# Setup phase of the gated cross-attention kernel: staging of the Wq/Wk head quads and the Wv/Wo loads, with their semaphores

A Trainium2 kernel in raw Bass, reviewed for correctness before it was run.

## The reference

~~~python
import numpy as np
import jax
import jax.numpy as jnp
def _softmax(x, axis=-1):
    return jax.nn.softmax(x, axis=axis)
def _gelu(x):
    return jax.nn.gelu(x, approximate=True)
def _silu(x):
    return jax.nn.silu(x)
def _sigmoid(x):
    return jax.nn.sigmoid(x)
def _layernorm(x, axis=-1, eps=1e-05):
    m = jnp.mean(x, axis=axis, keepdims=True)
    v = jnp.var(x, axis=axis, keepdims=True)
    return (x - m) / jnp.sqrt(v + eps)
def _scatter_add(tgt, idx, src, axis=0):
    return tgt.at[idx].add(src)
def _segment_sum(src, seg, n):
    return jax.ops.segment_sum(src, seg, n)
kernel_name = 'mk_flamingo_gated_d1_seqx_r8_89dc6f'
def setup_inputs(seed: int=0):
    np.random.seed(seed)
    _w = jnp.asarray
    def _rec_inputs():
        import jax
        import jax.numpy as jnp
        _rk = jax.random.key(seed)
        x = -0.0003929 + 0.9999 * jax.random.normal(jax.random.fold_in(_rk, 1), (8, 100, 256), jnp.float32)
        _lenS = 100 - jax.random.randint(jax.random.fold_in(_rk, 7), (8,), 0, max(1, 100 // 4) + 1, jnp.int32)
        _lenS2 = 1444 - jax.random.randint(jax.random.fold_in(_rk, 8), (8,), 0, max(1, 1444 // 4) + 1, jnp.int32)
        _ctx_2048P = jax.random.normal(jax.random.fold_in(_rk, 11), (8, 16, 256), jnp.float32)
        _ctx_2048c = jax.random.dirichlet(jax.random.fold_in(_rk, 511), 0.3 * jnp.ones((16,), jnp.float32), (8, 1444))
        _ctx_2048t = jnp.einsum('bsk,bkd->bsd', _ctx_2048c, _ctx_2048P)
        _ctx_2048t = _ctx_2048t * jax.lax.rsqrt(jnp.mean(jnp.square(_ctx_2048t)) + 1e-12) * 0.953939
        ctx_2048 = 2.81802e-05 + 1.00001 * (_ctx_2048t + 0.3 * jax.random.normal(jax.random.fold_in(_rk, 611), (8, 1444, 256), jnp.float32))
        _g = jax.random.normal(jax.random.fold_in(_rk, 9001), (2, 1), jnp.float32)
        _g = jnp.sign(_g) * jnp.maximum(jnp.abs(_g), 1.0) + (_g == 0) * 1.0
        g_xattn = _g[0]
        g_ffn = _g[1]
        return (x, ctx_2048, g_xattn, g_ffn)
    x, ctx_2048, g_xattn, g_ffn = _rec_inputs()
    def _L0_xattn_setup():
        import jax, jax.numpy as jnp
        import numpy as np
        B, S, D = (8, 128, 256)
        H, HD = (16, 128)
        key = jax.random.key(seed)
        ks = jax.random.split(key, 6)
        fan_in = 1.0 / np.sqrt(D)
        return {'inputs_q': jax.random.normal(ks[0], (B, S, D), jnp.float32), 'inputs_kv': jax.random.normal(ks[1], (B, S, D), jnp.float32), 'Wq': jax.random.normal(ks[2], (D, H * HD), jnp.float32) * fan_in, 'Wk': jax.random.normal(ks[3], (D, H * HD), jnp.float32) * fan_in, 'Wv': jax.random.normal(ks[4], (D, H * HD), jnp.float32) * fan_in, 'Wo': jax.random.normal(ks[5], (H * HD, D), jnp.float32) * (1.0 / np.sqrt(H * HD))}
    _L0_xattn_all = _L0_xattn_setup()
    _L0_xattn_in = {k: v for k, v in _L0_xattn_all.items() if k in ('Wq', 'Wk', 'Wv', 'Wo')}
    del _L0_xattn_all
    def _L0_ffn_setup():
        import jax, jax.numpy as jnp
        import numpy as np
        TOP_K = 6
        CAP_FACTOR = 2
        def _shared_swiglu(x, wg, wu, wd):
            return jax.nn.silu(x @ wg.T) * (x @ wu.T) @ wd.T
        key = jax.random.key(seed)
        ks = jax.random.split(key, 8)
        B, S, D, E, F, FS = (4, 256, 256, 64, 176, 352)
        scale = jnp.float32(0.02)
        return {'hidden_states': jax.random.normal(ks[0], (B, S, D), jnp.float32), 'gate_w': jax.random.normal(ks[1], (E, D), jnp.float32) * scale, 'w_gate': jax.random.normal(ks[2], (E, F, D), jnp.float32) * scale, 'w_up': jax.random.normal(ks[3], (E, F, D), jnp.float32) * scale, 'w_down': jax.random.normal(ks[4], (E, D, F), jnp.float32) * scale, 'sh_gate': jax.random.normal(ks[5], (FS, D), jnp.float32) * scale, 'sh_up': jax.random.normal(ks[6], (FS, D), jnp.float32) * scale, 'sh_down': jax.random.normal(ks[7], (D, FS), jnp.float32) * scale}
    _L0_ffn_all = _L0_ffn_setup()
    _L0_ffn_in = {k: v for k, v in _L0_ffn_all.items() if k in ('gate_w', 'w_gate', 'w_up', 'w_down', 'sh_gate', 'sh_up', 'sh_down')}
    del _L0_ffn_all
    return {'x': x, 'ctx_2048': ctx_2048, 'g_xattn': g_xattn, 'g_ffn': g_ffn, 'L0_xattn_Wq': _L0_xattn_in['Wq'], 'L0_xattn_Wk': _L0_xattn_in['Wk'], 'L0_xattn_Wv': _L0_xattn_in['Wv'], 'L0_xattn_Wo': _L0_xattn_in['Wo'], 'L0_ffn_gate_w': _L0_ffn_in['gate_w'], 'L0_ffn_w_gate': _L0_ffn_in['w_gate'], 'L0_ffn_w_up': _L0_ffn_in['w_up'], 'L0_ffn_w_down': _L0_ffn_in['w_down'], 'L0_ffn_sh_gate': _L0_ffn_in['sh_gate'], 'L0_ffn_sh_up': _L0_ffn_in['sh_up'], 'L0_ffn_sh_down': _L0_ffn_in['sh_down']}
def reference(x, ctx_2048, g_xattn, g_ffn, L0_xattn_Wq, L0_xattn_Wk, L0_xattn_Wv, L0_xattn_Wo, L0_ffn_gate_w, L0_ffn_w_gate, L0_ffn_w_up, L0_ffn_w_down, L0_ffn_sh_gate, L0_ffn_sh_up, L0_ffn_sh_down):
    import jax
    import jax.numpy as jnp
    def _L0_xattn_ref(inputs_q, inputs_kv, Wq, Wk, Wv, Wo):
        import jax, jax.numpy as jnp
        import numpy as np
        B, S, D = (8, 128, 256)
        H, HD = (16, 128)
        b, sq, _ = inputs_q.shape
        skv = inputs_kv.shape[1]
        q = (inputs_q @ Wq).reshape(b, sq, H, HD) * (1.0 / np.sqrt(HD))
        k = (inputs_kv @ Wk).reshape(b, skv, H, HD)
        v = (inputs_kv @ Wv).reshape(b, skv, H, HD)
        scores = jnp.einsum('bqhd,bkhd->bhqk', q, k)
        attn = jax.nn.softmax(scores, axis=-1)
        ctx = jnp.einsum('bhqk,bkhd->bqhd', attn, v).reshape(b, sq, H * HD)
        return ctx @ Wo
    def _L0_ffn_ref(hidden_states, gate_w, w_gate, w_up, w_down, sh_gate, sh_up, sh_down):
        import jax, jax.numpy as jnp
        import numpy as np
        TOP_K = 6
        CAP_FACTOR = 2
        def _shared_swiglu(x, wg, wu, wd):
            return jax.nn.silu(x @ wg.T) * (x @ wu.T) @ wd.T
        B, S, D = hidden_states.shape
        E = gate_w.shape[0]
        x = hidden_states.reshape(-1, D)
        N = x.shape[0]
        A = N * TOP_K
        C = CAP_FACTOR * ((A + E - 1) // E)
        scores = jax.nn.softmax(x @ gate_w.T, axis=-1)
        topk_w, topk_idx = jax.lax.top_k(scores, TOP_K)
        topk_w = topk_w / (topk_w.sum(-1, keepdims=True) + 1e-20)
        flat_e = topk_idx.reshape(-1)
        flat_w = topk_w.reshape(-1)
        order = jnp.argsort(flat_e)
        se = flat_e[order]
        st = order // TOP_K
        sw = flat_w[order]
        counts = jnp.bincount(flat_e, length=E)
        offsets = jnp.cumsum(counts) - counts
        pos = jnp.arange(A) - offsets[se]
        valid = pos < C
        pos_c = jnp.minimum(pos, C - 1)
        buf = jnp.zeros((E, C, D), x.dtype).at[se, pos_c].add(jnp.where(valid[:, None], x[st], jnp.zeros((), x.dtype)))
        g = jnp.einsum('ecd,efd->ecf', buf, w_gate)
        u = jnp.einsum('ecd,efd->ecf', buf, w_up)
        eo = jnp.einsum('ecf,edf->ecd', jax.nn.silu(g) * u, w_down)
        gathered = eo[se, pos_c] * (sw * valid.astype(sw.dtype))[:, None]
        y = jnp.zeros_like(x).at[st].add(gathered).reshape(B, S, D)
        return y + _shared_swiglu(hidden_states, sh_gate, sh_up, sh_down)
    x = x + jnp.tanh(g_xattn[0]) * _L0_xattn_ref(_layernorm(x, axis=-1), ctx_2048, L0_xattn_Wq, L0_xattn_Wk, L0_xattn_Wv, L0_xattn_Wo)
    x = x + jnp.tanh(g_ffn[0]) * _L0_ffn_ref(_layernorm(x, axis=-1), L0_ffn_gate_w, L0_ffn_w_gate, L0_ffn_w_up, L0_ffn_w_down, L0_ffn_sh_gate, L0_ffn_sh_up, L0_ffn_sh_down)
    return x
_drawn_inputs = setup_inputs
def setup_inputs(seed=0):
    import zlib
    import numpy as np
    out = dict(_drawn_inputs(seed))
    spreads = {}
    factors = {'L0_ffn_gate_w': 8.0,
     'L0_ffn_w_gate': 8.0,
     'L0_ffn_w_up': 8.0,
     'L0_ffn_w_down': 8.0,
     'L0_ffn_sh_gate': 3.274,
     'L0_ffn_sh_up': 3.278,
     'L0_ffn_sh_down': 3.265}
    for name, (base, spread) in spreads.items():
        noise = np.random.default_rng([zlib.crc32(name.encode()), seed]).standard_normal(out[name].shape)
        drawn = base * np.exp(spread * noise) if base else spread * noise
        out[name] = jnp.asarray(drawn.astype(out[name].dtype))
    for name, factor in factors.items():
        out[name] = (out[name] * factor).astype(out[name].dtype)
    return out
~~~

## The kernel before

This version passed the check below.

Parts that the change does not touch are left out, as marked.

~~~python
from contextlib import ExitStack
import numpy as np
import concourse.bass as bass
from concourse import mybir
ALU = mybir.AluOpType
ACT = mybir.ActivationFunctionType
AX = mybir.AxisListType
F32 = mybir.dt.float32
F16 = mybir.dt.float16
BF16 = mybir.dt.bfloat16
U32 = mybir.dt.uint32
B, S, D = 8, 100, 256
H, HD = 16, 128
KV = 1444
DC = D // 128
KC = 12
KP = -(-KV // KC)
KLAST = KV - (KC - 1) * KP
KPAD = KC * KP
Q = H * S
TILES = -(-Q // 128)
TLAST = Q - (TILES - 1) * 128
PAIRS = B // 2
EPS = 1e-5
QSCALE = float(HD) ** -0.5
PSCALE = 16384.0
F16MAX = 65504.0
E, F, FS, TOPK = 64, 176, 352, 6
NTOK = B * S
CAP = 2 * -(-NTOK * TOPK // E)
SC = 2
SP_ = CAP // SC
FP = 88
FC = F // FP
FSC = FS // FP
SHARED_UP = (5, 6, 4)
DUMP = E * CAP
SUMP = 95
assert (NTOK + CAP) % SUMP == 0 and DUMP == 128 * SP_
RW = D + 1 + E
UN = 8
STEPS = 2 * TILES
GROUPS = [(0, 1), (2, 3), (4, 5), (6, 7), (8, 9), (10, 11, 12)]
NG = len(GROUPS)
def tile_rows(t):
    return TLAST if t % TILES == TILES - 1 else 128
def group_of(t):
    return min((t % TILES) // 2, NG - 1)
def group_width(g):
    return sum(tile_rows(t) for t in GROUPS[g])
AHEAD = 3
Q_AFTER = {n: AHEAD + n for n in range(H // 2 - AHEAD)}
AHEAD_EARLY = {26: [(0, 0)], 27: [(1, 0), (1, 1)]}
AHEAD_LATE = {26: [(0, 1)], 28: [(2, 0), (2, 1)]}
TBANKS = KC // 4
def t_fills(s):
    return [("T", s - 1, k) for k in range(TBANKS)] if 1 <= s <= STEPS else []
def q_fills(s):
    return [("q", Q_AFTER[s], c) for c in range(DC)] if s in Q_AFTER else []
def ahead_fills(s, late):
    return [("ahead", hp, c) for hp, c in (AHEAD_LATE if late else AHEAD_EARLY).get(s, [])]
FILL = {}
for _s in range(STEPS + 3):
    for _f in t_fills(_s) + q_fills(_s) + ahead_fills(_s, False) + ahead_fills(_s, True):
        FILL[_f] = len(FILL)
FILLS = len(FILL)
N_AT = {3 + n // 2: [n - n % 2, n - n % 2 + 1] for n in range(H)}
def n_fills(s, first):
    return [("N", h, 0) for h in N_AT.get(s, [])] if first else []
FIRST_FILL = {}
for _s in range(STEPS + 3):
# ... lines 72 to 75 left out
PV = {}
# ... lines 77 to 85 left out
Y_STEP = {16: 0, 28: 1}
ALL_STEPS = STEPS + 3
ROUTE_AT = {0: 16, 1: 1}
ROUTE_STAGES = 12
LINKS = {0: 2, 1: 2, 6: 4, 7: 5, 8: 2, 10: 5, 11: 7}
BATCH_LINKS = sum(LINKS.values())
def links_before(stage):
    return sum(n for at, n in LINKS.items() if at < stage)
def routing_at(step, first):
    out = []
    for j, start in ROUTE_AT.items():
        if 0 <= step - start < ROUTE_STAGES and not (j == 1 and first):
            out.append((-1 if j == 1 else 0, step - start))
    return out
XFILLS = PAIRS
assert XFILLS == 4 and H % 4 == 0
SETUP_FILLS = H + XFILLS
FIRST_FILLS = SETUP_FILLS + AHEAD * DC
LATER_FILLS = FIRST_FILLS + len(FIRST_FILL) - FILLS
assert SETUP_FILLS % 2 == 0 and AHEAD * DC % 2 == 0
def fill_number(f, i, first):
    if first:
        return FIRST_FILLS + FIRST_FILL[f], FIRST_FILL[f] % 2
    return LATER_FILLS + i * FILLS + FILL[f], FILL[f] % 2
QUADS = H // 4
PIECES = 10
def gated_cross_attention_moe(nc, x, ctx_rows, ctx_cols, wq_t, wk_t, wv_t, wo, g_xattn, g_ffn, gate_t,
                              egu_t, ed_t, sg_t, su_t, sd_t, out):
    xn_rows = nc.dram_tensor("xn_rows", [DUMP + NTOK * TOPK, RW], F32, kind="Internal").ap()
    moe_sum = [nc.dram_tensor(f"moe_sum{n}", [NTOK + CAP, D], F32, kind="Internal").ap() for n in range(2)]
    x1_rows = nc.dram_tensor("x1_rows", [B, S, D], F32, kind="Internal").ap()
    xnt_cols = nc.dram_tensor("xnt_cols", [128, DC, NTOK], F32, kind="Internal").ap()
    stack = ExitStack()
    with stack:
        def sb(where, name, shape, dt=F32):
            return where.enter_context(nc.sbuf_tensor(name, shape, dt))
        def sem(name):
            return stack.enter_context(nc.semaphore(name))
        ps = stack.enter_context(nc.psum_tensor("ps", [128, 8, 512], F32))
        scores = ps[:, 0:3, :].rearrange("p a n -> p (a n)")
        stage = ps[:, 3:5, :]
        setup_bank = ps[:, 3:7, :]
        acc = ps[:, 5:7, :]
        yps = ps[:, 7, :]
        row_ps = yps[:, D:D + DC * S]
        logit_ps = yps[:, D:D + E]
        pos_ps = yps[:, D + 2 * E:D + 3 * E]
        ident = sb(stack, "ident", [128, 128])
        gates = sb(stack, "gates", [128, 4])
        stats = sb(stack, "stats", [128, B, 6])
# ... lines 136 to 149 left out
        KS = 4
# ... lines 151 to 186 left out
        x_norm = sb(setup, "x_norm", [128, B, D])
        w_raw = sb(setup, "w_raw", [128, 2, 2, 4, D])
        setup.close()
        wv_raw = n_hi[:].bitcast(F32).rearrange("p h c d -> p h (c d)")
        wo_raw = n_lo[:].bitcast(F32).rearrange("p h c d -> p h (c d)")
        probs = sb(attn, "probs", [128, 2, KPAD])
        pt_hi = [sb(attn, f"pt_hi{n}", [128, KC, group_width(4 + n)], F16) for n in range(2)]
# ... lines 194 to 210 left out
        NW = 4
# ... lines 212 to 217 left out
        xe = sb(ffn, "xe", [SP_, UN, SC, D + 1 + UN])
        xet_hi = sb(ffn, "xet_hi", [128, 2, DC, CAP], F16)
        xet_lo = sb(ffn, "xet_lo", [128, 2, DC, CAP], BF16)
        act = sb(ffn, "act", [FP, 2, FC, CAP])
        hid = sb(ffn, "hid", [FP, 2, FC, CAP])
        hid_hi = sb(ffn, "hid_hi", [FP, 2, FC, CAP], F16)
        hid_lo = sb(ffn, "hid_lo", [FP, 2, FC, CAP], BF16)
        eo = sb(ffn, "eo", [SP_, 2, SC, D])
        back = sb(ffn, "back", [128, 2, B, D])
        ffn.close()
        s_x, s_g, s_ident = sem("s_x"), sem("s_g"), sem("s_ident")
        s_dve, s_pool = sem("s_dve"), sem("s_pool")
        s_var, s_std, s_xnorm, s_tanh = sem("s_var"), sem("s_std"), sem("s_xnorm"), sem("s_tanh")
        s_w = [sem("s_w0"), sem("s_w1")]
        s_wused, s_wn = sem("s_wused"), sem("s_wn")
        s_full, s_hi, s_free = sem("s_full"), sem("s_hi"), sem("s_free")
        s_twobanks, s_part = sem("s_twobanks"), sem("s_part")
        s_scores, s_max, s_exp, s_inv, s_norm = (sem(n) for n in ("s_scores", "s_max", "s_exp", "s_inv", "s_norm"))
        s_accfull, s_uhi, s_accfree = sem("s_accfull"), sem("s_uhi"), sem("s_accfree")
        s_yfull, s_yfree = sem("s_yfull"), sem("s_yfree")
        s_yst = [sem("s_yst0"), sem("s_yst1")]
        s_raw = [sem("s_raw0"), sem("s_raw1")]
        s_split = sem("s_split")
        s_pads, s_seen = sem("s_pads"), sem("s_seen")
        s_z, s_zero = sem("s_z"), sem("s_zero")
        s_xin = [sem("s_xin0"), sem("s_xin1")]
        s_res, s_gw, s_fw, s_xnt = sem("s_res"), sem("s_gw"), sem("s_fw"), sem("s_xnt")
        s_row, s_rowps, s_rowt, s_rowst = sem("s_row"), sem("s_rowps"), sem("s_rowt"), sem("s_rowst")
        s_logit, s_nmx, s_ex, s_pos, s_slot, s_scat = (sem(n) for n in ("s_logit", "s_nmx", "s_ex", "s_pos", "s_slot", "s_scat"))
        s_shsplit, s_lasthi = sem("s_shsplit"), sem("s_lasthi")
        s_moments, s_scale = sem("s_moments"), sem("s_scale")
        s_route = sem("s_route")
        s_dseen, s_lseen = sem("s_dseen"), sem("s_lseen")
        s_const = sem("s_const")
        s_shup, s_shact, s_shh, s_shdown, s_shout = (sem(n) for n in ("s_shup", "s_shact", "s_shh", "s_shdown", "s_shout"))
        s_we = [sem(f"s_we{n}") for n in range(4)]
        s_xe = [sem(f"s_xe{n}") for n in range(UN)]
        s_guhi, s_wdhi, s_gulo, s_wlo = sem("s_guhi"), sem("s_wdhi"), sem("s_gulo"), sem("s_wlo")
        s_xt, s_xhi, s_xlo = sem("s_xt"), sem("s_xhi"), sem("s_xlo")
        s_up, s_act, s_hid, s_hhi, s_hlo, s_down, s_eo = (sem(n) for n in ("s_up", "s_act", "s_hid", "s_hhi", "s_hlo", "s_down", "s_eo"))
        s_add = [sem("s_add0"), sem("s_add1")]
        s_back = [sem("s_back0"), sem("s_back1")]
        s_out, s_fin = sem("s_out"), sem("s_fin")
        xr = x.rearrange("b s d -> s b d")
        heads4 = lambda w, n: w[bass.ds(n * 4 * HD, 4 * HD), :].rearrange("(h p) d -> p h d", p=HD)
        block = stack.enter_context(nc.Block())
        @block.sync
        def _(sp):
            sp.dma_start(x_in[0:S, :, :], xr).then_inc(s_x, 16)
            sp.dma_start(gates[:, 0:1], g_xattn.partition_broadcast(128)).then_inc(s_g, 16)
            sp.dma_start(gates[:, 1:2], g_ffn.partition_broadcast(128)).then_inc(s_g, 16)
            def weights(n):
                if n >= 2:
                    sp.wait_ge(s_wused, n - 1)
                sp.dma_start(w_raw[:, n % 2, 0], heads4(wq_t, n)).then_inc(s_w[n % 2], 16)
                sp.dma_start(w_raw[:, n % 2, 1], heads4(wk_t, n)).then_inc(s_w[n % 2], 16)
            def context(n, fresh, pieces=range(PIECES)):
                for k in pieces:
                    if not (fresh and k < 2):
                        sp.wait_ge(s_split, n * PIECES + k - 1)
                    dst = raw[:, k % 2]
                    if k < 4:
                        c, half = k // 2, k % 2
                        sp.dma_start(dst, ctx_cols[bass.ds(n, 1), c * 128:(c + 1) * 128, half * (KV // 2):(half + 1) * (KV // 2)]
                                     .rearrange("o p n -> (o p) n")).then_inc(s_raw[k % 2], 16)
                    else:
                        c = 2 * (k - 4)
                        dst = dst[:, 0:2 * D].rearrange("p (c d) -> p c d", c=2)
                        src = ctx_rows[bass.ds(n, 1), :, :].rearrange("o n d -> (o n) d")
                        if c + 2 < KC:
                            sp.dma_start(dst[0:KP], src[c * KP:(c + 2) * KP, :].rearrange("(c p) d -> p c d", p=KP)).then_inc(s_raw[k % 2], 16)
                        else:
                            sp.dma_start(dst[0:KP, 0], src[c * KP:(c + 1) * KP, :]).then_inc(s_raw[k % 2], 16)
                            sp.dma_start(dst[0:KLAST, 1], src[(c + 1) * KP:KV, :]).then_inc(s_raw[k % 2], 16)
            weights(0)
            context(0, True, [0])
            weights(1)
            context(0, True, [1, 2, 3])
            for n in range(2, QUADS):
                weights(n)
                context(0, False, [n + 2])
            sp.dma_start(wv_raw, wv_t.rearrange("(h p) d -> p h d", p=HD)).then_inc(s_wn, 16)
            context(0, False, [QUADS + 2, QUADS + 3])
            sp.dma_start(wo_raw, wo.rearrange("(h p) d -> p h d", p=HD)).then_inc(s_wn, 16)
            context(0, False, range(QUADS + 4, PIECES))
            context(1, False)
            sp.wait_ge(s_z, 2)
            groups = xn_rows[0:DUMP].rearrange("(p r) d -> p r d", p=128)
            sp.dma_start(groups[:, :, 0:D], row[:, 0:1, 0:D].to_broadcast([128, SP_, D])).then_inc(s_zero, 16)
            sp.dma_start(groups[:, :, D + 1:RW], row[:, 0:1, 0:E].to_broadcast([128, SP_, E])).then_inc(s_zero, 16)
            sp.dma_start(xn_rows[0:DUMP, D:D + 1].rearrange("(p r) d -> p (r d)", p=E), empty.bitcast(F32), allow_slow_non_contiguous=True).then_inc(s_zero, 16)
            for n in range(2):
                sp.dma_start(moe_sum[n].rearrange("(p r) d -> p r d", p=SUMP),
                             row[0:SUMP, 0:1, 0:D].to_broadcast([SUMP, (NTOK + CAP) // SUMP, D])).then_inc(s_zero, 16)
            sp.dma_start(gate_w[:], gate_t.rearrange("(c p) e -> p c e", p=128)).then_inc(s_gw, 16)
            for j in range(2):
                sp.dma_start(x1_pair[0:S, j], x[j]).then_inc(s_xin[j], 16)
            with sp.Fori(1, PAIRS) as i:
                for j in range(2):
                    context(2 * i + j, False)
                    sp.wait_ge(s_yst[j], 16 * i)
                    sp.sem_inc(s_lseen, 1)
                    sp.wait_ge(s_row, 2 * i + j - 1)
                    sp.sem_inc(s_lseen, 1)
                    sp.dma_start(x1_pair[0:S, j], x[bass.ds(2 * i + j, 1)].rearrange("o s d -> (o s) d")).then_inc(s_xin[j], 16)
            sp.wait_ge(s_free, fill_number(("q", H // 2 - 1, DC - 1), PAIRS - 1, False)[0] + 1)
            sp.dma_start(sgu[:, 0], sg_t.rearrange("(c p) f -> p c f", p=128)).then_inc(s_fw, 16)
            sp.dma_start(sgu[:, 1], su_t.rearrange("(c p) f -> p c f", p=128)).then_inc(s_fw, 16)
            sp.dma_start(shd[:], sd_t.rearrange("(c p) d -> p c d", p=FP)).then_inc(s_fw, 16)
            sp.wait_ge(s_rowst, 16 * (B - 1))
            sp.dma_start(xnt[:, :, 0:(B - 1) * S], xnt_cols[:, :, 0:(B - 1) * S]).then_inc(s_xnt, 16)
            sp.wait_ge(s_yfree, B + 1)
            def expert_weights(e, k, fresh):
                if not fresh:
                    sp.wait_ge(s_wlo, e - NW + 1)
                one = lambda w: w[bass.ds(e, 1)]
                sp.dma_start(wgu[:, k], one(egu_t).rearrange("o p c f -> (o p) c f")).then_inc(s_we[k], 16)
                sp.dma_start(wd[:, k], one(ed_t).rearrange("o p c d -> (o p) c d")).then_inc(s_we[k], 16)
            def expert_rows(e, k, turn, adds, fresh):
                if not fresh:
                    sp.wait_ge(s_add[k % 2], adds)
                src = xn_rows[bass.ds(e * CAP, CAP), :].rearrange("(c p) d -> p c d", p=SP_)
                sp.dma_start(xe[:, k, :, 0:D + 1], src[:, :, 0:D + 1]).then_inc(s_xe[k], 16)
                sp.dma_start(xe[:, k, :, D + 1:D + 1 + UN],
                             xn_rows[bass.ds(e * CAP, CAP), bass.ds(D + 1 + turn * UN, UN)].rearrange("(c p) d -> p c d", p=SP_)).then_inc(s_xe[k], 16)
            for e in range(NW):
                expert_weights(e, e, True)
            for k in range(2):
# ... lines 346 to 358 left out
            for n in range(2):
                sp.wait_ge(s_add[n], 16 * SC * (E // 2))
                for half in range(2):
                    sp.dma_start(back[0:S, n, half * (B // 2):(half + 1) * (B // 2)],
                                 moe_sum[n][half * (NTOK // 2):(half + 1) * (NTOK // 2), :].rearrange("(b s) d -> s b d", s=S)).then_inc(s_back[n], 16)
            for half in range(2):
                bs = slice(half * (B // 2), (half + 1) * (B // 2))
                sp.wait_ge(s_fin, half + 1)
                sp.dma_start(out[bs].rearrange("b s d -> s b d"), result[0:S, bs]).then_inc(s_out, 16)
            sp.wait_ge(s_out, 32)
        @block.gpsimd
        def _(pool):
            link = [0]
            def chain(ins):
                link[0] += 1
                ins.then_inc(s_pool, 1)
                pool.wait_ge(s_pool, link[0])
            chain(nc.gpsimd.memset(ident[:], 0.0))
            nc.gpsimd.affine_select(out=ident[:], in_=ident[:], compare_op=ALU.not_equal, fill=1.0, base=0,
                                    pattern=[[-1, 128]], channel_multiplier=1).then_inc(s_ident, 1)
            nc.gpsimd.memset(row[:, 0], 0.0).then_inc(s_z, 1)
# ... lines 380 to 382 left out
            def split(n, j, s_base):
                for k in range(PIECES):
                    loads = 16 * (n * (PIECES // 2 + (k % 2)) + k // 2 + 1) + (16 if k == PIECES - 1 else 0)
                    pool.wait_ge(s_raw[k % 2], loads)
                    pool.sem_inc(s_seen, 1)
                    if k < 4:
                        c, half = k // 2, k % 2
                        cols = slice(half * (KV // 2), (half + 1) * (KV // 2))
                        parts = [(raw[:, k % 2], ct_hi[:, j, c, cols], ct_lo[:, j, c, cols])]
                    else:
# ... lines 393 to 400 left out
                    last.then_inc(s_pool, 1)
                    pool.wait_ge(s_pool, s_base + n * PIECES + k + 1)
                    for src, hi, lo in parts:
                        last = nc.gpsimd.tensor_tensor(lo, src, hi, ALU.subtract)
# ... lines 405 to 433 left out
            link[0] += 1
            pool.wait_ge(s_pool, s_base + 2 * PIECES + 1)
            nc.gpsimd.affine_select(out=tri[:], in_=tri[:], compare_op=ALU.is_gt, fill=0.0, base=0,
                                    pattern=[[1, S]], channel_multiplier=-1).then_inc(s_const, 1)
# ... lines 438 to 448 left out
            store_transposed(B - 2)
            link[0] = s_base + 1 + B * PIECES
            pool.wait_ge(s_fw, 48)
            chain(nc.gpsimd.tensor_scalar(sgu_hi[:], sgu[:], F16MAX, -F16MAX, ALU.min, ALU.max))
# ... lines 453 to 474 left out
        def _(sc):
# ... lines 476 to 479 left out
            nc.scalar.activation(gates[:, 2:4], gates[:, 0:2], ACT.Tanh).then_inc(s_tanh, 1)
            def high(n, dst, src, scale=1.0):
                sc.wait_ge(s_full, n + 1)
                nc.scalar.activation(dst, src, ACT.Copy, scale=scale).then_inc(s_hi, 1)
            with sc.Fori(0, H // 4) as i:
                for k in range(4):
                    high(4 * i + k, m_hi[:, bass.ds(4 * i + k, 1)].rearrange("p o c d -> p (o c d)"), setup_bank[:, k, :])
            for u in range(XFILLS):
                high(H + u, xt_hi[:, :, u * 2 * S:(u + 1) * 2 * S], setup_bank[:, u, 0:DC * 2 * S].rearrange("p (c t) -> p c t", c=DC))
            def q_high(n, hp, c, bank):
                high(n, q_hi[:, c, :, hp * 2 * S:(hp + 1) * 2 * S].rearrange("p j (h s) -> p j h s", h=2),
                     stage[:, bank, 0:4 * S].rearrange("p (h j s) -> p j h s", h=2, j=2))
            for hp in range(AHEAD):
                for c in range(DC):
                    q_high(SETUP_FILLS + hp * DC + c, hp, c, (hp * DC + c) % 2)
            def route(b, stage_no, dst=row_t):
                if stage_no == 2:
                    sc.wait_ge(s_rowps, b + 1)
                    if not isinstance(b, int) or 0 < b < B - 1:
                        sc.wait_ge(s_rowst, 16 * b)
                    nc.scalar.activation(dst, row_ps.rearrange("p (c t) -> p c t", c=DC), ACT.Copy).then_inc(s_rowt, 1)
                elif stage_no == 5:
                    sc.wait_ge(s_nmx, b + 1)
# ... lines 503 to 566 left out
            def expert_out(e, k, adds):
# ... lines 568 to 571 left out
                for h in range(SC):
                    ins = nc.scalar.activation(eo[:, k2, h], (ps[0:SP_, 2], yps[0:SP_])[k2][:, h * D:(h + 1) * D], ACT.Copy,
                                               scale=xe[:, k, h, D + 1 + k:D + 2 + k])
                ins.then_inc(s_eo, 1)
# ... lines 576 to 611 left out
        def _(dve):
# ... lines 613 to 626 left out
            nc.vector.tensor_scalar(rstd[0:S], mean_var[0:S, :, 1], EPS, None, ALU.add).then_inc(s_var, 1)
            def low(n, dst, src, hi):
                dve.wait_ge(s_hi, n + 1)
                nc.vector.tensor_tensor(dst, src, hi, ALU.subtract).then_inc(s_free, 1)
            for h in range(H):
                low(h, m_lo[:, h].rearrange("p c d -> p (c d)"), setup_bank[:, h % 4, :], m_hi[:, h].rearrange("p c d -> p (c d)"))
                if h == 0:
                    dve.wait_ge(s_std, 1)
# ... lines 635 to 639 left out
            for u in range(XFILLS):
                cols = slice(u * 2 * S, (u + 1) * 2 * S)
                low(H + u, xt_lo[:, :, cols], setup_bank[:, u, 0:DC * 2 * S].rearrange("p (c t) -> p c t", c=DC), xt_hi[:, :, cols])
            nc.vector.memset(probs[:, :, KV:KPAD], 0.0).then_inc(s_pads, 1)
            dve.wait_ge(s_tanh, 1)
            def q_low(n, hp, c, bank):
                part = lambda q: q[:, c, :, hp * 2 * S:(hp + 1) * 2 * S].rearrange("p j (h s) -> p j h s", h=2)
                low(n, part(q_lo), stage[:, bank, 0:4 * S].rearrange("p (h j s) -> p j h s", h=2, j=2), part(q_hi))
            for hp in range(AHEAD):
# ... lines 649 to 714 left out
            def pair(i, first, last):
                def fill_lo(f):
# ... lines 717 to 722 left out
                    else:
                        _, t, k = f
                        m = tile_rows(t)
                        off = 128 * (t % TILES - GROUPS[group_of(t)][0])
                        part = lambda p: p[group_of(t) % 2][0:KP, 4 * k:4 * k + 4, off:off + m]
                        low(n, part(pt_lo), src[0:KP, :].rearrange("p (c q) -> p c q", c=4)[:, :, 0:m], part(pt_hi))
                for s in range(ALL_STEPS):
# ... lines 730 to 762 left out
                    if s in Y_STEP:
                        j = Y_STEP[s]
                        dve.wait_ge(s_yfull, 2 * i + j + 1)
                        dve.wait_ge(s_xin[j], 16 * (i + 1))
                        nc.vector.scalar_tensor_tensor(out=x1_pair[0:S, j], in0=yps[0:S, 0:D], scalar=gates[0:S, 2:3], in1=x1_pair[0:S, j],
                                                       op0=ALU.mult, op1=ALU.add).then_inc(s_yfree, 1)
                    for j, stage_no in routing_at(s, first):
# ... lines 770 to 780 left out
            def shared_hidden(u):
                half, fc = divmod(u, FSC)
                dve.wait_ge(s_shact, u + 1)
                nc.vector.tensor_tensor(sh_h[:, fc, half * (NTOK // 2):(half + 1) * (NTOK // 2)], sh_act[:, u % 3],
                                        ps[0:FP, SHARED_UP[u % 3], 0:NTOK // 2], ALU.mult).then_inc(s_shh, 1)
            for stage_no in (0, 1, 4):
# ... lines 787 to 822 left out
                    if not (last and k == UN - 1):
                        rows_low(e + 1, (k + 1) % 2)
                    if not (last and k >= UN - 2):
                        up_low(e + 2, (k + 2) % NW)
                    hidden(e, k2)
                    if not (last and k >= UN - 2):
                        down_low(e + 2, (k + 2) % NW)
                    hidden_low(e, k2)
            rows_low(0, 0)
            turn(0, True, False)
            with dve.Fori(1, E // UN - 1) as i:
                turn(i, False, False)
            turn(E // UN - 1, False, True)
            dve.wait_ge(s_back[0], 32)
            chain(nc.vector.scalar_tensor_tensor(out=x1[0:S], in0=back[0:S, 0], scalar=gates[0:S, 3:4], in1=x1[0:S],
                                                 op0=ALU.mult, op1=ALU.add))
            dve.wait_ge(s_back[1], 32)
            for half in range(2):
                bs = slice(half * (B // 2), (half + 1) * (B // 2))
                nc.vector.scalar_tensor_tensor(out=result[0:S, bs], in0=back[0:S, 1, bs], scalar=gates[0:S, 3:4], in1=x1[0:S, bs],
                                               op0=ALU.mult, op1=ALU.add).then_inc(s_fin, 1)
        @block.tensor
        def _(pe):
            def take(n):
                pe.wait_ge(s_free, n - 1)
            def products(dst, pairs, first=True, last=True):
                steps = [(l, r) for lh, ll, rh, rl in pairs for l, r in ((lh, rh), (lh, rl), (ll, rh))]
                for n, (l, r) in enumerate(steps):
                    ins = nc.tensor.matmul(dst, l, r, start=first and n == 0, stop=last and n == len(steps) - 1)
                return ins
            def transposes(src, n, bank, s_done):
                for c in range(DC):
                    for j in range(2):
                        col = (c * 2 + j) * S
                        ins = nc.tensor.transpose(bank[:, col:col + S], src[0:S, 2 * n + j, c * 128:(c + 1) * 128], ident[0:S, 0:S])
                ins.then_inc(s_done, 1)
            pe.wait_ge(s_ident, 1)
            for i in range(QUADS // 2):
                for k in range(2):
                    pe.wait_ge(s_w[k], 32 * (i + 1))
                    for h in range(4):
                        if i or k:
                            pe.wait_ge(s_free, (2 * i + k) * 4 + h - 3)
                        for c in range(DC):
                            ins = nc.tensor.matmul(setup_bank[:, h, c * D:(c + 1) * D], w_raw[:, k, 0, h, c * 128:(c + 1) * 128],
                                                   w_raw[:, k, 1, h, :], start=True, stop=True)
                        ins.then_inc(s_full, 1)
                    nc.tensor.transpose(yps[:, 0:128], ident[:], ident[:]).then_inc(s_wused, 1)
            for u in range(XFILLS):
                pe.wait_ge(s_xnorm, 2 * u + 2)
                pe.wait_ge(s_free, H + u - 3)
                transposes(x_norm, u, setup_bank[:, u], s_full)
            pe.wait_ge(s_pads, 1)
            def q_fill(n, bank, pair_no, hp, c):
                take(n)
                for h in range(2):
                    dst = stage[:, bank, h * 2 * S:(h + 1) * 2 * S]
                    cols = slice(c * 128, (c + 1) * 128)
                    toks = bass.ds(pair_no * 2 * S, 2 * S)
                    ins = products(dst, [(m_hi[:, 2 * hp + h, k, cols], m_lo[:, 2 * hp + h, k, cols], xt_hi[:, k, toks], xt_lo[:, k, toks])
                                         for k in range(DC)])
                ins.then_inc(s_full, 1)
            for hp in range(AHEAD):
                for c in range(DC):
                    q_fill(SETUP_FILLS + hp * DC + c, (hp * DC + c) % 2, 0, hp, c)
            def route(b, stage_no, j, rows=row_t):
                if stage_no == 2:
                    if not (isinstance(b, int) and b == 0):
                        pe.wait_ge(s_slot, b)
                    pe.wait_ge(s_row, b + 1)
                    for c in range(DC):
                        ins = nc.tensor.transpose(row_ps[:, c * S:(c + 1) * S], row[0:S, j, c * 128:(c + 1) * 128], ident[0:S, 0:S])
                    ins.then_inc(s_rowps, 1)
                elif stage_no == 3:
                    pe.wait_ge(s_gw, 16)
                    pe.wait_ge(s_rowt, b + 1)
                    for c in range(DC):
                        ins = nc.tensor.matmul(logit_ps[0:S], rows[:, c], gate_w[:, c, :], start=c == 0, stop=c == DC - 1)
                    ins.then_inc(s_logit, 1)
                elif stage_no == 9:
                    pe.wait_ge(s_route, b * BATCH_LINKS + links_before(9))
                    nc.tensor.matmul(pos_ps[0:S], ones[0:S, :], seen[0:S], start=True, stop=False)
                    nc.tensor.matmul(pos_ps[0:S], tri[0:S, :], mask[0:S], start=False, stop=True).then_inc(s_pos, 1)
            def pair(i, first, last):
                def fill(f):
                    kind, hp, c = f
                    n, bank = fill_number(f, i, first)
                    if kind == "T":
                        t_fill(n, bank, hp, c)
                    elif kind == "N":
                        pe.wait_ge(s_wn, 32)
                        take(n)
                        for d in range(DC):
                            ins = nc.tensor.matmul(stage[:, bank, d * D:(d + 1) * D], wv_raw[:, hp, d * 128:(d + 1) * 128], wo_raw[:, hp, :],
                                                   start=True, stop=True)
                        ins.then_inc(s_full, 1)
                    else:
                        q_fill(n, bank, i + (kind == "ahead"), hp, c)
                def t_fill(n, bank, t, k):
                    if k == 0:
                        pe.wait_ge(s_norm, i * STEPS + t + 1)
                    take(n)
                    for c in range(4):
                        ins = nc.tensor.transpose(stage[0:KP, bank, c * 128:(c + 1) * 128],
                                                  probs[:, t % 2, (4 * k + c) * KP:(4 * k + c + 1) * KP], ident[:])
                    ins.then_inc(s_full, 1)
                def weighted_sum(j, g, c0, c1):
                    w = group_width(g)
                    if c0 == 0:
                        pe.wait_ge(s_accfree, i * 2 * NG * DC + (j * NG + g) * DC + 1)
                        pe.wait_ge(s_free, fill_number(("T", j * TILES + GROUPS[g][-1], TBANKS - 1), i, first)[0] + 1)
                        if g == 0:
                            pe.wait_ge(s_split, (2 * i + j + 1) * PIECES)
                    for c in range(c0, c1):
                        for d in range(DC):
                            cols = slice(d * 128, (d + 1) * 128)
                            ins = products(acc[:, d, 0:w], [(c_hi[0:KP, j, c, cols], c_lo[0:KP, j, c, cols],
                                                             pt_hi[g % 2][0:KP, c, 0:w], pt_lo[g % 2][0:KP, c, 0:w])],
                                           first=c == 0, last=c == KC - 1)
                            if c == KC - 1:
                                ins.then_inc(s_accfull, 1)
                for s in range(ALL_STEPS):
                    fills = t_fills(s)
                    if s < STEPS:
                        j, t = divmod(s, TILES)
                        m = tile_rows(s)
                        if t == 0:
                            pe.wait_ge(s_split, (2 * i + j) * PIECES + 4)
                        hp = min(((s + 1) * 128 - 1) // (2 * S), H // 2 - 1)
                        if s == 0:
                            pe.wait_ge(s_free, FIRST_FILLS if first else LATER_FILLS + i * FILLS)
                        elif AHEAD <= hp and s < TILES:
                            pe.wait_ge(s_free, fill_number(("q", hp, DC - 1), i, first)[0] + 1)
                        pe.wait_ge(s_exp, i * STEPS + s + 1)
# ... lines 957 to 995 left out
                    if s in Y_STEP:
                        j = Y_STEP[s]
                        pe.wait_ge(s_accfree, i * 2 * NG * DC + (j + 1) * NG * DC + 1)
                        pe.wait_ge(s_yfree, 2 * i + j + 1)
                        ins = products(yps[0:S, 0:D], [(ut_hi[:, c, h * S:(h + 1) * S], ut_lo[:, c, h * S:(h + 1) * S],
                                                        n_hi[:, h, c, :], n_lo[:, h, c, :]) for h in range(H) for c in range(DC)])
                        ins.then_inc(s_yfull, 1)
# ... lines 1003 to 1008 left out
            def shared_up(u):
                half, fc = divmod(u, FSC)
                toks = slice(half * (NTOK // 2), (half + 1) * (NTOK // 2))
                cols = slice(fc * FP, (fc + 1) * FP)
                if u >= 3:
# ... lines 1014 to 1030 left out
            for b in range(B):
                if b >= 2:
                    pe.wait_ge(s_shout, b - 1)
                for fc in range(FSC):
                    ins = nc.tensor.matmul(stage[0:S, b % 2, 0:D], sh_h[:, fc, b * S:(b + 1) * S], shd[:, fc, :], start=fc == 0, stop=fc == FSC - 1)
                ins.then_inc(s_shdown, 1)
            pe.wait_ge(s_shout, B)
            def rows_in(e, k, guard, loads):
# ... lines 1039 to 1041 left out
                for c in range(DC):
                    for h in range(SC):
                        ins = nc.tensor.transpose(stage[:, k % 2, c * CAP + h * SP_:c * CAP + (h + 1) * SP_],
                                                  xe[:, k, h, c * 128:(c + 1) * 128], ident[0:SP_, 0:SP_])
                ins.then_inc(s_xt, 1)
            def up(e, k, guard):
# ... lines 1048 to 1051 left out
                k2 = k % 2
                for which, dst in enumerate((ps[0:FP, k2], acc[0:FP, k2])):
                    for fc in range(FC):
                        cols = slice(which * F + fc * FP, which * F + (fc + 1) * FP)
                        ins = products(dst[:, fc * CAP:(fc + 1) * CAP], [(wgu_hi[:, k, c, cols], wgu_lo[:, k, c, cols],
                                                                          xet_hi[:, k2, c], xet_lo[:, k2, c]) for c in range(DC)])
                ins.then_inc(s_up, 1)
            def down(e, k, guard):
# ... lines 1060 to 1062 left out
                k2 = k % 2
                dst = (ps[0:SP_, 2], yps[0:SP_])[k2]
                for h in range(SC):
                    slots = slice(h * SP_, (h + 1) * SP_)
                    ins = products(dst[:, h * D:(h + 1) * D], [(hid_hi[:, k2, fc, slots], hid_lo[:, k2, fc, slots],
                                                                wd_hi[:, k, fc], wd_lo[:, k, fc]) for fc in range(FC)])
                ins.then_inc(s_down, 1)
# ... lines 1070 to 1083 left out
def kernel(**inputs):
# ... lines 1085 to 1089 left out
    def chunks(w, p):
        e, r, c = w.shape
        return w.reshape(e, r // p, p, c).transpose(0, 2, 1, 3)
    ins = {
        "x": a["x"],
        "ctx_rows": a["ctx_2048"],
        "ctx_cols": a["ctx_2048"].transpose(0, 2, 1),
        "wq_t": a["L0_xattn_Wq"].T,
        "wk_t": a["L0_xattn_Wk"].T,
        "wv_t": a["L0_xattn_Wv"].T,
        "wo": a["L0_xattn_Wo"],
        "g_xattn": a["g_xattn"],
        "g_ffn": a["g_ffn"],
# ... lines 1103 to 1111 left out
    for name, v in ins.items():
        v = _np.ascontiguousarray(v)
        arrays[f"in_{name}"] = v
        args.append(nc.dram_tensor(f"in_{name}", v.shape, _mybir.dt.from_np(v.dtype), kind="ExternalInput").ap())
    args.append(nc.dram_tensor("out_y", (8, 100, 256), _mybir.dt.float32, kind="ExternalOutput").ap())
    gated_cross_attention_moe(nc, *args)
    r = _run(nc, [arrays], core_ids=[0])
    return r.results[0]["out_y"]
~~~

## The change

The change lets all four quads of Wq and Wk load at the start, so the sync queue no longer waits for the tensor engine to hand back a slot of `w_raw`. Quads 0 and 1 keep the two slots of `w_raw`. Quads 2 and 3 borrow heads 8 to 15 of `wv_raw` and `wo_raw`, which are idle until the N products. Wv and Wo then arrive in halves: heads 0 to 7 at once, heads 8 to 15 after the tensor engine has used the borrowed space.

~~~diff
--- before.py
+++ after.py
@@ -257,8 +257,12 @@
         s_up, s_act, s_hid, s_hhi, s_hlo, s_down, s_eo = (sem(n) for n in ("s_up", "s_act", "s_hid", "s_hhi", "s_hlo", "s_down", "s_eo"))
         s_add = [sem("s_add0"), sem("s_add1")]
         s_back = [sem("s_back0"), sem("s_back1")]
         s_out, s_fin = sem("s_out"), sem("s_fin")
+        def m_factors(n):
+            if n < 2:
+                return w_raw[:, n, 0], w_raw[:, n, 1]
+            return wv_raw[:, 4 * n:4 * n + 4], wo_raw[:, 4 * n:4 * n + 4]
         xr = x.rearrange("b s d -> s b d")
         heads4 = lambda w, n: w[bass.ds(n * 4 * HD, 4 * HD), :].rearrange("(h p) d -> p h d", p=HD)
         block = stack.enter_context(nc.Block())
         @block.sync
@@ -266,12 +270,10 @@
             sp.dma_start(x_in[0:S, :, :], xr).then_inc(s_x, 16)
             sp.dma_start(gates[:, 0:1], g_xattn.partition_broadcast(128)).then_inc(s_g, 16)
             sp.dma_start(gates[:, 1:2], g_ffn.partition_broadcast(128)).then_inc(s_g, 16)
             def weights(n):
-                if n >= 2:
-                    sp.wait_ge(s_wused, n - 1)
-                sp.dma_start(w_raw[:, n % 2, 0], heads4(wq_t, n)).then_inc(s_w[n % 2], 16)
-                sp.dma_start(w_raw[:, n % 2, 1], heads4(wk_t, n)).then_inc(s_w[n % 2], 16)
+                for dst, w in zip(m_factors(n), (wq_t, wk_t)):
+                    sp.dma_start(dst, heads4(w, n)).then_inc(s_w[n % 2], 16)
             def context(n, fresh, pieces=range(PIECES)):
                 for k in pieces:
                     if not (fresh and k < 2):
                         sp.wait_ge(s_split, n * PIECES + k - 1)
@@ -289,18 +291,23 @@
                         else:
                             sp.dma_start(dst[0:KP, 0], src[c * KP:(c + 1) * KP, :]).then_inc(s_raw[k % 2], 16)
                             sp.dma_start(dst[0:KLAST, 1], src[(c + 1) * KP:KV, :]).then_inc(s_raw[k % 2], 16)
             weights(0)
+            weights(1)
             context(0, True, [0])
-            weights(1)
-            context(0, True, [1, 2, 3])
-            for n in range(2, QUADS):
-                weights(n)
-                context(0, False, [n + 2])
-            sp.dma_start(wv_raw, wv_t.rearrange("(h p) d -> p h d", p=HD)).then_inc(s_wn, 16)
-            context(0, False, [QUADS + 2, QUADS + 3])
-            sp.dma_start(wo_raw, wo.rearrange("(h p) d -> p h d", p=HD)).then_inc(s_wn, 16)
-            context(0, False, range(QUADS + 4, PIECES))
+            weights(2)
+            context(0, True, [1])
+            weights(3)
+            context(0, False, [2, 3, 4, 5])
+            half = H // 2
+            rows8 = lambda w, n: w[n * half * HD:(n + 1) * half * HD, :].rearrange("(h p) d -> p h d", p=HD)
+            sp.dma_start(wv_raw[:, 0:half], rows8(wv_t, 0)).then_inc(s_wn, 16)
+            context(0, False, [6, 7])
+            sp.dma_start(wo_raw[:, 0:half], rows8(wo, 0)).then_inc(s_wn, 16)
+            context(0, False, [8, 9])
+            sp.wait_ge(s_wused, 2)
+            sp.dma_start(wv_raw[:, half:H], rows8(wv_t, 1)).then_inc(s_wn, 16)
+            sp.dma_start(wo_raw[:, half:H], rows8(wo, 1)).then_inc(s_wn, 16)
             context(1, False)
             sp.wait_ge(s_z, 2)
             groups = xn_rows[0:DUMP].rearrange("(p r) d -> p r d", p=128)
             sp.dma_start(groups[:, :, 0:D], row[:, 0:1, 0:D].to_broadcast([128, SP_, D])).then_inc(s_zero, 16)
@@ -862,13 +869,15 @@
                     pe.wait_ge(s_w[k], 32 * (i + 1))
                     for h in range(4):
                         if i or k:
                             pe.wait_ge(s_free, (2 * i + k) * 4 + h - 3)
+                        first, second = m_factors(2 * i + k)
                         for c in range(DC):
-                            ins = nc.tensor.matmul(setup_bank[:, h, c * D:(c + 1) * D], w_raw[:, k, 0, h, c * 128:(c + 1) * 128],
-                                                   w_raw[:, k, 1, h, :], start=True, stop=True)
+                            ins = nc.tensor.matmul(setup_bank[:, h, c * D:(c + 1) * D], first[:, h, c * 128:(c + 1) * 128], second[:, h, :],
+                                                   start=True, stop=True)
                         ins.then_inc(s_full, 1)
-                    nc.tensor.transpose(yps[:, 0:128], ident[:], ident[:]).then_inc(s_wused, 1)
+                    if i:
+                        nc.tensor.transpose(yps[:, 0:128], ident[:], ident[:]).then_inc(s_wused, 1)
             for u in range(XFILLS):
                 pe.wait_ge(s_xnorm, 2 * u + 2)
                 pe.wait_ge(s_free, H + u - 3)
                 transposes(x_norm, u, setup_bank[:, u], s_full)
@@ -909,9 +918,9 @@
                     n, bank = fill_number(f, i, first)
                     if kind == "T":
                         t_fill(n, bank, hp, c)
                     elif kind == "N":
-                        pe.wait_ge(s_wn, 32)
+                        pe.wait_ge(s_wn, 64)
                         take(n)
                         for d in range(DC):
                             ins = nc.tensor.matmul(stage[:, bank, d * D:(d + 1) * D], wv_raw[:, hp, d * 128:(d + 1) * 128], wo_raw[:, hp, :],
                                                    start=True, stop=True)
~~~

## The check

The check is the build for the chip, then a run in the instruction-level simulator with its race detector on. The run must end, and the outputs must be finite and agree with the reference within bounds. The ways it can end:

A. it passes
B. a data race: two accesses to the same memory (SBUF, PSUM or DRAM) that nothing orders, a PSUM bank conflict among them
C. a semaphore race: a wait that different increments can meet, or an increment or clear that is not ordered with a wait and can change what the wait sees
D. deadlock or hang: instructions wait on each other for ever, whether the build finds the cycle, the simulator stops, or the run times out
E. NaN or inf turns up in an output or on the way
F. wrong values: finite, but they differ from the reference by more than the check allows
G. a read of memory that was never written or still holds another tile's data, or an access out of bounds
H. the build refuses the kernel: no space, an operand or instruction that the hardware rules do not allow, or a check of the builder such as low-precision accumulation
I. the chip stops the program with an error

## The review, before the run

**Borrowed space in `wv_raw` and `wo_raw`.** `m_factors(2)` and `m_factors(3)` give heads 8:12 and 12:16, each `[128, 4, 256]`, which matches `heads4(w, n)`. The tensor engine reads them at i = 1. It then raises `s_wused` twice through the transposes under `if i:`. Sync waits `sp.wait_ge(s_wused, 2)` before it loads `wv_raw[:, half:H]` and `wo_raw[:, half:H]`. Both the reads and the earlier DMA writes are ordered before the overwrite. Safe.

**First half of Wv/Wo.** Heads 0:8 are disjoint from the borrowed heads. `n_hi` and `n_lo` must exist before `setup.close()`, because the views over them are made right after it. Their allocation lines are not shown, but the old code filled `wv_raw` while quads 2 and 3 could still sit in `w_raw`, so they do not overlap `w_raw`. An overlap with another early buffer looks unlikely.

**`s_wn`.** There are four DMAs of 16, and the visible wait asks for 64, the whole total. No part of one DMA can stand in for another. Safe.

**N products in place.** Head h of `wv_raw` covers exactly `n_hi[:, h]`, and the same holds for `wo_raw` and `n_lo`. That is unchanged.

**`s_w[0]` and `s_w[1]`.** This is the place that deserves the least trust.
- `weights(n)` still signals `s_w[n % 2]`. Quads 0 and 2 share `s_w[0]`; quads 1 and 3 share `s_w[1]`. Each quad adds 2 × 16 = 32.
- The tensor engine still waits `pe.wait_ge(s_w[k], 32 * (i + 1))`: 32 at i = 0 and 64 at i = 1.
- Before, `sp.wait_ge(s_wused, n - 1)` kept `weights(2)` from being issued until quad 0's matmuls were done. The value 32 could only mean quad 0.
- That wait is gone. Sync now issues `weights(0)`, `weights(1)`, context piece 0, `weights(2)`, context piece 1 and `weights(3)` with no wait between them. Its first wait after that is on `s_split` inside `context(0, False, [2, 3, 4, 5])`. That depends on the context split, not on the tensor engine's wait.
- So four DMAs worth 64 can be in flight on `s_w[0]` while the tensor engine waits for 32. For example, 16 from quad 0's Wq, 12 from its Wk and 4 from quad 2 make 32 with `w_raw[:, 0, 1]` only partly landed.

The Trainium skill, "DMA: Bandwidth & Descriptors", says that completion is not FIFO per issuing engine. It also says that two DMAs in flight on one semaphore can fill each other's count, and asks for one semaphore per in-flight slot. The visible code elsewhere keeps this rule, with one semaphore per slot, such as `s_raw`, `s_xin` and `s_we`, or with one wait for the full total. The wait for 64 is sound because it is the total; both waits for 32 are ambiguous.

**Deadlock.** Pool's splits of batch 0 do not need the second half of Wv/Wo. The tensor engine reaches both `s_wused` increments with only `s_ident`, `s_w` and `s_free`. Sync's wait for 2 is met, and the N fills come later. No cycle.

**Context pieces.** The lists [0], [1], [2..5], [6, 7], [8, 9] cover 0 to 9 once and in order. Pieces 0 and 1 stay fresh.

**Python names.** `half` is rebound later in sync, but every `rows8` call comes before that, and `context` has its own local. `first` in the tensor block is shadowed by parameters in `products` and `pair`. Safe.

**Shapes and numerics.** The matmul operands keep their `[128, 128]` and `[128, 256]` float32 shapes. The arithmetic is the same.

**Reuse of `w_raw` by `probs`.** By the sizes, `probs` covers `x_in` and part of `x_norm`, not `w_raw`; the vector engine's memset follows all the setup `low` calls, which follow the matmuls and the transposes. This is unchanged.

The likeliest report is the ambiguous wait on `s_w`. A detector that tracks only memory could name the reads of `w_raw` instead. A model with ordered DMA completion would let it pass.

A 0.13, B 0.07, C 0.74, D 0.01, E 0.01, F 0.01, G 0.02, H 0.01, I 0.00

Forecast: C

## The result

The version failed with a semaphore race.

~~~text
SemaphoreRace: PE (I-6223) waits for semaphore $109 s_w0 >= 32, which can be met by SP (I-55) (incremented it to 16), SP (I-56) (incremented it to 32) and also by SP (I-60) (incremented it to 48), SP (I-61) (incremented it to 64): on hardware the wait may pass after either.
~~~

## The repair

A later version passed the same check. Against the failing version:

~~~diff
--- before.py
+++ after.py
@@ -222,19 +222,19 @@
         hid = sb(ffn, "hid", [FP, 2, FC, CAP])
         hid_hi = sb(ffn, "hid_hi", [FP, 2, FC, CAP], F16)
         hid_lo = sb(ffn, "hid_lo", [FP, 2, FC, CAP], BF16)
         eo = sb(ffn, "eo", [SP_, 2, SC, D])
         back = sb(ffn, "back", [128, 2, B, D])
         ffn.close()
         s_x, s_g, s_ident = sem("s_x"), sem("s_g"), sem("s_ident")
         s_dve, s_pool = sem("s_dve"), sem("s_pool")
         s_var, s_std, s_xnorm, s_tanh = sem("s_var"), sem("s_std"), sem("s_xnorm"), sem("s_tanh")
-        s_w = [sem("s_w0"), sem("s_w1")]
+        s_w = [sem(f"s_w{n}") for n in range(QUADS)]
         s_wused, s_wn = sem("s_wused"), sem("s_wn")
         s_full, s_hi, s_free = sem("s_full"), sem("s_hi"), sem("s_free")
         s_twobanks, s_part = sem("s_twobanks"), sem("s_part")
         s_scores, s_max, s_exp, s_inv, s_norm = (sem(n) for n in ("s_scores", "s_max", "s_exp", "s_inv", "s_norm"))
         s_accfull, s_uhi, s_accfree = sem("s_accfull"), sem("s_uhi"), sem("s_accfree")
         s_yfull, s_yfree = sem("s_yfull"), sem("s_yfree")
         s_yst = [sem("s_yst0"), sem("s_yst1")]
         s_raw = [sem("s_raw0"), sem("s_raw1")]
         s_split = sem("s_split")
@@ -266,19 +266,19 @@
         heads4 = lambda w, n: w[bass.ds(n * 4 * HD, 4 * HD), :].rearrange("(h p) d -> p h d", p=HD)
         block = stack.enter_context(nc.Block())
         @block.sync
         def _(sp):
             sp.dma_start(x_in[0:S, :, :], xr).then_inc(s_x, 16)
             sp.dma_start(gates[:, 0:1], g_xattn.partition_broadcast(128)).then_inc(s_g, 16)
             sp.dma_start(gates[:, 1:2], g_ffn.partition_broadcast(128)).then_inc(s_g, 16)
             def weights(n):
                 for dst, w in zip(m_factors(n), (wq_t, wk_t)):
-                    sp.dma_start(dst, heads4(w, n)).then_inc(s_w[n % 2], 16)
+                    sp.dma_start(dst, heads4(w, n)).then_inc(s_w[n], 16)
             def context(n, fresh, pieces=range(PIECES)):
                 for k in pieces:
                     if not (fresh and k < 2):
                         sp.wait_ge(s_split, n * PIECES + k - 1)
                     dst = raw[:, k % 2]
                     if k < 4:
                         c, half = k // 2, k % 2
                         sp.dma_start(dst, ctx_cols[bass.ds(n, 1), c * 128:(c + 1) * 128, half * (KV // 2):(half + 1) * (KV // 2)]
                                      .rearrange("o p n -> (o p) n")).then_inc(s_raw[k % 2], 16)
@@ -860,19 +860,19 @@
             def transposes(src, n, bank, s_done):
                 for c in range(DC):
                     for j in range(2):
                         col = (c * 2 + j) * S
                         ins = nc.tensor.transpose(bank[:, col:col + S], src[0:S, 2 * n + j, c * 128:(c + 1) * 128], ident[0:S, 0:S])
                 ins.then_inc(s_done, 1)
             pe.wait_ge(s_ident, 1)
             for i in range(QUADS // 2):
                 for k in range(2):
-                    pe.wait_ge(s_w[k], 32 * (i + 1))
+                    pe.wait_ge(s_w[2 * i + k], 32)
                     for h in range(4):
                         if i or k:
                             pe.wait_ge(s_free, (2 * i + k) * 4 + h - 3)
                         first, second = m_factors(2 * i + k)
                         for c in range(DC):
                             ins = nc.tensor.matmul(setup_bank[:, h, c * D:(c + 1) * D], first[:, h, c * 128:(c + 1) * 128], second[:, h, :],
                                                    start=True, stop=True)
                         ins.then_inc(s_full, 1)
                     if i:
~~~

## Which parts matter

Each of these was run through the same check:

- only the part of the repair at lines 231 to 231 (from `s_w = [sem("s_w0"), sem("s_w1")]`) of the failing version: failed with a semaphore race, as before
- only the part of the repair at lines 275 to 275 (from `sp.dma_start(dst, heads4(w, n)).then_inc(s_w[n % 2], 16)`) of the failing version: was refused by the build ("IndexError: list index out of range /   line 1126, in kernel: gated_cross_attention_moe(nc, *args) /   line 268, in gated_cross_attention_moe: @block.sync")
- only the part of the repair at lines 869 to 869 (from `pe.wait_ge(s_w[k], 32 * (i + 1))`) of the failing version: was refused by the build ("IndexError: list index out of range /   line 1126, in kernel: gated_cross_attention_moe(nc, *args) /   line 851, in gated_cross_attention_moe: @block.tensor")
- the repair without its part at lines 231 to 231 (from `s_w = [sem("s_w0"), sem("s_w1")]`) of the failing version: was refused by the build ("IndexError: list index out of range /   line 1126, in kernel: gated_cross_attention_moe(nc, *args) /   line 268, in gated_cross_attention_moe: @block.sync")
- the repair without its part at lines 275 to 275 (from `sp.dma_start(dst, heads4(w, n)).then_inc(s_w[n % 2], 16)`) of the failing version: failed with a semaphore race, as before
- the repair without its part at lines 869 to 869 (from `pe.wait_ge(s_w[k], 32 * (i + 1))`) of the failing version: deadlocked ("DeadlockException: Deadlock detected! / simulate(): machine quiescent with 17 timeline(s) still parked — deadlock: /   core 0 I-14828: parked on SemWait { wait: SyncWait { sync_type: semaphore, id: 115, ant_name: Some("s_full"), wait_mode: sem_ge_reg, wait_value: None, wait_reg: Some("Activation_tmp_1482") }, receive_overhead_ns: 4 }")

## Why

**The fault.** The loads of four weight quads share two semaphores. `weights(n)` signals `s_w[n % 2]`, so quads 0 and 2 both count on `s_w[0]`, and quads 1 and 3 both count on `s_w[1]`. Each quad adds two DMAs of 16, which is 32. The tensor engine waits `pe.wait_ge(s_w[k], 32 * (i + 1))`: 32 at i = 0 and 64 at i = 1.

In the passing version, `sp.wait_ge(s_wused, n - 1)` stood in front of `weights(2)`. It was met only by the transpose that followed quad 0's matmuls, and those followed the wait for 32. When the tensor engine waited, only quad 0 could have signalled `s_w[0]`, so 32 had one meaning. The change removed that wait because quad 2 no longer overwrites `w_raw`. That reasoning covers the buffer only; the same line also kept the count unambiguous.

**How the message arises.** After the two gate loads, sync issues its DMAs in this order:

- `weights(0)`: two on `s_w[0]`
- `weights(1)`: two on `s_w[1]`
- context piece 0: one DMA
- `weights(2)`: two on `s_w[0]`

`context(0, True, [0])` and `context(0, True, [1])` skip their wait, because `fresh and k < 2` holds, so nothing holds sync back. If I-55 and I-56 are quad 0's loads, I-57 and I-58 are quad 1's and I-59 is the context piece. I-60 and I-61 are then quad 2's. This matches the report exactly: 16 and 32 from the first pair, 48 and 64 from the second. The waiter is the tensor engine's wait for 32 on `s_w0`, at i = 0, k = 0.

By the code, the wait for 32 on `s_w[1]` has the same fault, since quads 1 and 3 are issued with no tensor-engine wait between them. The run stopped at the first report, so this second race was not shown. The waits for 64 are each for a semaphore's whole total and have one meaning.

**The repair.** It has three parts, and the runs show that none can be left out.

- `s_w = [sem(f"s_w{n}") for n in range(QUADS)]` makes four semaphores. Alone, it leaves the race, because the loads still use `n % 2`. Without it, the build stops with an IndexError, since `s_w[2]` does not exist.
- `.then_inc(s_w[n], 16)` gives each quad its own count. Without it, `s_w[0]` still collects 64 against a wait for 32, and the race returns.
- `pe.wait_ge(s_w[2 * i + k], 32)` waits on the quad about to be read. Without it, the tensor engine at i = 1, k = 0 waits for 64 on `s_w[0]`, which only ever reaches 32. That wait comes before quad 2's matmuls, which raise `s_full` for the scalar engine's next `high`. The printed scalar-engine line, parked on `s_full`, fits this. The tensor engine's own line is not printed.

With all three, each semaphore totals 32 and the one wait printed for it is for 32, so the wait can pass only when both loads of that quad have landed. This cures the ordering rather than silencing the check, and it keeps the early loads.

The repair leaves the borrowed halves of `wv_raw` and `wo_raw`, the `s_wused` wait for 2, the `s_wn` wait for 64 and the context order as they were. The repaired version passes with them, so none of them caused the failure.

## On a chip

Yes, by the Trainium skill's page "DMA: Bandwidth & Descriptors": a DMA's semaphore counts engines that finish independently, and a later DMA on the same semaphore can fill an earlier one's count, with stale data observed on trn2. Here quad 0's matmuls, and by the code quad 1's too, could read parts of `w_raw` before they landed and give wrong products without an error. This kernel was not run on a chip.

## The review in hindsight

The forecast was right, with the right cause. The deciding step was to ask what the removed `sp.wait_ge(s_wused, n - 1)` had guarded besides the buffer, and to conclude "The value 32 could only mean quad 0."

The review then listed sync's issue order and saw that the fresh context pieces add no wait before `weights(2)`. It set 64 in flight against a wait for 32. The tool's four increments, to 16, 32, 48 and 64, are that count. The review also saw that the wait for 64 is sound because it is the total.

Its clearance of the borrowed heads, `s_wn`, `s_wused` and the context lists is borne out by the repair, which keeps them all and passes. No real flaw stands out.

## What to carry to other kernels

When a change gives a load a fresh buffer and drops the wait that protected the old one, check whether that wait also kept two DMAs apart on one semaphore. For each wait, add up every increment that can be issued before it passes, those already landed included; if the sum exceeds the waited value, the wait may not say which DMA landed. The repair gave each quad's pair of loads its own semaphore and waited for the pair's full total. Change the allocation, the increment and the wait together: here, leaving out any one brought the race back, broke the build or deadlocked.
